# A change to a kernel

A Trainium2 kernel in raw Bass. Each change is traced through the code before it is run; then its result is given, and at the end why.

## The inputs

From the reference program:

~~~python
kernel_name = 'mk_hybrid_d1_jaxref_r8_0aa94e'
~~~

The reference program's inputs, by name, type and shape:

~~~text
L0_attn_a_x: float32 [4, 512, 256]
L0_attn_a_wq_down: float32 [192, 256]
L0_attn_a_wq_up: float32 [2048, 192]
L0_attn_a_wq_rope: float32 [1024, 192]
L0_attn_a_q_norm_w: float32 [192]
L0_attn_a_wkv_down: float32 [64, 256]
L0_attn_a_kv_norm_w: float32 [64]
L0_attn_a_wkv_up: float32 [4096, 64]
L0_attn_a_wk_rope: float32 [64, 256]
L0_attn_a_wo: float32 [256, 2048]
L0_attn_b_W_in: float32 [256, 256]
L0_attn_b_W_out: float32 [256, 256]
L0_attn_b_log_A: float32 [32, 8]
L0_attn_b_W_dt: float32 [32, 256]
L0_attn_b_b_dt: float32 [32]
L0_ffn_lut: float32 [16]
L0_ffn_gate_idx: int32 [688, 256]
L0_ffn_up_idx: int32 [688, 256]
L0_ffn_down_idx: int32 [256, 688]
~~~

## The kernel

This version passes the check below. Parts that the changes do not touch are left out, as marked.

~~~python
import concourse.bass as bass
from concourse import mybir
from contextlib import ExitStack
F32 = mybir.dt.float32
F32R = mybir.dt.float32r
BF16 = mybir.dt.bfloat16
I32 = mybir.dt.int32
ALU = mybir.AluOpType
ACT = mybir.ActivationFunctionType
P = 128
BATCH, SEQ, DIM = 4, 512, 256
TB = SEQ // P
CK = DIM // P
HEADS, NOPE, ROPE, DV = 16, 128, 64, 128
QR, KR = 192, 64
QB = QR - P
DOWN = QR + KR + ROPE
G = 4
UNITS = TB * (HEADS // G)
BLOCKS = (HEADS // G) * TB * (TB + 1) // 2
# ... lines 21 to 27 left out
SM_SCALE = float(NOPE + ROPE) ** -0.5
# ... lines 29 to 33 left out
def tile_of(n):
    return n // (HEADS // G)
def blocks_before(n):
    if n < 0:
        return blocks_before(UNITS + n) - blocks_before(UNITS)
    return sum(tile_of(m) + 1 for m in range(n))
def heads_per(n):
    return max(1, G // 2 ** tile_of(n))
def groups_before(n):
    if n < 0:
        return groups_before(UNITS + n) - groups_before(UNITS)
    return sum(G // heads_per(m) for m in range(n))
GROUPS = groups_before(UNITS)
def heads_through(k):
    if k < 0:
        return k + 1
    ends = [G * n + h for n in range(UNITS) for h in range(heads_per(n), G + 1, heads_per(n))]
    return ends[k]
def step_of(b, nb, step, n, *k):
    if 0 <= n < UNITS:
        step(b, n, *k)
    elif n >= UNITS and nb is not None:
        step(nb, n - UNITS, *k)
def free_after(e, sem, count):
    if not (isinstance(count, int) and count <= 0):
        e.wait_ge(sem, count)
# ... lines 60 to 70 left out
def build(nc, x_in, wq_down, wq_up, wq_rope, q_norm_w, wkv_down, kv_norm_w, wkv_up, wk_rope, wo,
# ... lines 72 to 74 left out
    with ctx:
# ... lines 76 to 89 left out
        cos2 = keep("cos2", [P, TB, ROPE], F32)
        sin2 = keep("sin2", [P, TB, ROPE], F32)
# ... lines 92 to 96 left out
        qn_a = keep("qn_a", [P, 1], F32)
        qn_b = keep("qn_b", [P, 1], F32)
        kvn = keep("kvn", [P, KR], F32)
# ... lines 100 to 103 left out
        scratch = keep("scratch", [P, 2 * G + 1], F32)
# ... lines 105 to 113 left out
        bias_m = keep("bias_m", [P, 2, G], F32)
        den = keep("den", [P, 2, G], F32)
        rden = keep("rden", [P, 2, G], F32)
# ... lines 117 to 121 left out
        wa_hi = r1("wa_hi", [P, HEADS, 2, KR], F32R)
        wa_lo = r1("wa_lo", [P, HEADS, 2, KR], F32R)
        wb_hi = r1("wb_hi", [P, HEADS, 2, KR], F32R)
        wb_lo = r1("wb_lo", [P, HEADS, 2, KR], F32R)
# ... lines 126 to 142 left out
        k_rot = r2("k_rot", [P, TB, ROPE], F32)
# ... lines 144 to 148 left out
        v_hl = r2("v_hl", [P, TB, 2, KR], F32R)
        prep_at = r2.at
        q_tok = r2("q_tok", [P, 2, G, P], F32)
        q_rot = r2("q_rot", [P, G, ROPE], F32)
        qt_hi = r2("qt_hi", [P, 2, G, P], F32R)
        qt_lo = r2("qt_lo", [P, 2, G, P], F32R)
        prob = r2("prob", [P, 2, G, SEQ], F32)
        late_at = r2.at
        pt_hi = r2("pt_hi", [P, 2, G, P], F32R)
        pt_lo = r2("pt_lo", [P, 2, G, P], F32R)
        o_a = r2("o_a", [P, 2, G, P], F32R)
        o_b = r2("o_b", [P, 2, G, P], F32R)
        r2f = Arena(nc, r2_at, r2_size)
        silu = r2f("silu", [P, 2, SEQ], F32)
        h_f = r2f("h_f", [P, 2, SEQ], F32)
        xp_hi = r2f("xp_hi", [P, CK, SEQ], F32R)
        xp_lo = r2f("xp_lo", [P, CK, SEQ], F32R)
        sp = r2f("sp", [P, CK, SEQ], F32)
        dts = r2f("dts", [P, CK, SEQ], F32)
        decay = r2f("decay", [P, CK, SEQ], F32)
        ys = r2f("ys", [P, CK, SEQ], F32)
        y_hi = r2f("y_hi", [P, CK, SEQ], F32R)
        y_lo = r2f("y_lo", [P, CK, SEQ], F32R)
        ssm_nat = nc.alloc_sbuf_tensor_at("ssm_nat", [P, 3, CK, DIM], F32, offset=r2_at)
        r2p = Arena(nc, prep_at, late_at - prep_at)
        wqr = r2p("wqr", [P, HEADS // 2, QR + QB], F32)
        dn_nat = r2p("dn_nat", [P, 3, DIM], F32)
        wkn = r2p("wkn", [P, HEADS, KR], F32)
        wv2 = nc.alloc_sbuf_tensor_at("wv2", [P, HEADS, 2, KR], F32, offset=late_at - 4 * G * SEQ)
        wo_t = nc.alloc_sbuf_tensor_at("wo_t", [P, HEADS, DIM], F32, offset=late_at)
        GC = GT * DIM // 11
        hot = r2("hot", [P, GC], F32)
        GU_CHUNKS, DN_CHUNKS = GT * DIM // GC, -(-CK * INTER // GC)
        bank = [nc.alloc_psum_tensor(f"bank{i}", [P, 512], F32) for i in range(8)]
        def sem(name):
            return ctx.enter_context(nc.semaphore(name))
        x_in_s = [sem(f"x_in{b}") for b in range(BATCH)]
        const_in, bias_in, ident_in, tables_in = sem("const_in"), sem("bias_in"), sem("ident_in"), sem("tables_in")
        dnat_in, ssm_in, wkn_in, wv_in, wqr_in, wo_in = (
            sem(n) for n in ("dnat_in", "ssm_in", "wkn_in", "wv_in", "wqr_in", "wo_in"))
        wqu_in = [sem(f"wqu_in{k}") for k in range(2)]
        gu_in, dn_in = sem("gu_in"), sem("dn_in")
        consts = sem("consts")
# ... lines 192 to 197 stand in the diff
        prep_mm, prep_act, prep_dve = sem("prep_mm"), sem("prep_act"), sem("prep_dve")
        ln_stats, ln_aggr, ln_ref, ln_norm = (
            sem(n) for n in ("ln_stats", "ln_aggr", "ln_ref", "ln_norm"))
        xt_mm, xt_hi_s, xt_lo_s = sem("xt_mm"), sem("xt_hi_s"), sem("xt_lo_s")
        dp_mm, dp_cp, sq, rms_ref, tok = (
            sem(n) for n in ("dp_mm", "dp_cp", "sq", "rms_ref", "tok"))
        at_mm, at_hi, at_lo = sem("at_mm"), sem("at_hi"), sem("at_lo")
        qa_mm, qa_cp, q_rope = sem("qa_mm"), sem("qa_cp"), sem("q_rope")
        qt_mm, qt_hi_s, qt_lo_s = sem("qt_mm"), sem("qt_hi_s"), sem("qt_lo_s")
        s_mm, s_max, s_exp = sem("s_mm"), sem("s_max"), sem("s_exp")
        recip_s, norm_a, norm_d = sem("recip_s"), sem("norm_a"), sem("norm_d")
        pt_mm, pt_hi_s, pt_lo_s, pv_mm = sem("pt_mm"), sem("pt_hi_s"), sem("pt_lo_s"), sem("pv_mm")
        o_hi_s, o_lo_s, y_mm = sem("o_hi_s"), sem("o_lo_s"), sem("y_mm")
        x_add = [sem(f"x_add{layer}") for layer in range(4)]
        class Ffn:
            def __init__(self, name):
                self.gu_mm, self.silu, self.hf, self.hhi, self.hlo, self.dn_mm = (
                    sem(name + n) for n in ("gu_mm", "silu", "hf", "hhi", "hlo", "dn_mm"))
        ffn = {1: Ffn("f1_"), 3: Ffn("f3_")}
        xp_mm, xp_hi_s, xp_lo_s, dt_mm = sem("xp_mm"), sem("xp_hi_s"), sem("xp_lo_s"), sem("dt_mm")
        sp_act, sp_relu, dt_sum, dec_s, scan_s = (
            sem(n) for n in ("sp_act", "sp_relu", "dt_sum", "dec_s", "scan_s"))
        y_hi_s, y_lo_s, so_mm = sem("y_hi_s"), sem("y_lo_s"), sem("so_mm")
        stored = sem("stored")
        block = ctx.enter_context(nc.Block())
        def t_down(c):
            def pe(e, o):
                for r, rows in ((0, P), (1, P), (2, ROPE)):
                    last = nc.tensor.transpose(o[:, r * P:r * P + rows], dn_nat[0:rows, r, c * P:(c + 1) * P],
                                               ident[0:rows, 0:rows])
                return last
            def act(e, o):
                return nc.scalar.copy(down_hi[:, c, :], o[:, 0:DOWN])
# ... lines 231 to 233 left out
        def split_scaled(o, hi, lo, s):
            def act(e, b):
                return nc.scalar.activation(hi, o(b), ACT.Copy, scale=s[:, 0:1])
            def dve(e, b):
                return nc.vector.scalar_tensor_tensor(out=lo, in0=o(b), scalar=s[:, 0:1],
                                                      in1=hi, op0=ALU.mult, op1=ALU.subtract)
            return act, dve
        def t_nope(part, k):
            hs = slice(8 * k, 8 * k + 8)
            hi, lo, s = ((wa_hi, wa_lo, qn_a), (wb_hi, wb_lo, qn_b))[part]
            def pe(e, o):
                for j in range(8):
                    last = nc.tensor.matmul(o[:, j * KR:(j + 1) * KR], wqu[:, 8 * k + j, part * P:(part + 1) * P],
# ... lines 247 to 250 left out
        def t_rope(part, k):
            hs = slice(8 * k, 8 * k + 8)
            hi, lo, s = ((wa_hi, wa_lo, qn_a), (wb_hi, wb_lo, qn_b))[part]
# ... lines 254 to 260 left out
        def t_wo_t(k):
# ... lines 262 to 267 left out
            def act(e, o):
                return nc.scalar.copy(wo_t[:, 2 * k, :], o[:, 0:DIM])
# ... lines 270 to 272 left out
        def t_ssm(j):
# ... lines 274 to 279 left out
            def act(e, o):
                return nc.scalar.copy(ssm_hi[:, j, :, :], o[:, :].rearrange("p (c n) -> p c n", c=CK))
# ... lines 282 to 285 left out
        def t_vo(k):
# ... lines 287 to 292 left out
            def act(e, o):
                nc.scalar.copy(wo_a[:, 2 * k:2 * k + 2, :], o[:, :].rearrange("p (h n) -> p h n", h=2))
                return nc.scalar.copy(wo_b[KR:P, 2 * k:2 * k + 2, :], o[KR:P, :].rearrange("p (h n) -> p h n", h=2))
            def dve(e, o):
                return nc.vector.tensor_tensor(wo_b[0:KR, 2 * k:2 * k + 2, :],
                                               o[0:KR, :].rearrange("p (h n) -> p h n", h=2),
                                               wo_a[0:KR, 2 * k:2 * k + 2, :], ALU.subtract)
            return pe, act, dve
        def t_gu(c, k):
# ... lines 302 to 309 left out
            def act(e, o):
                return nc.scalar.copy(gu_hi[:, c, c0:c1], o[:, 0:c1 - c0])
# ... lines 312 to 314 left out
        def t_dn(k):
# ... lines 316 to 324 left out
            def act(e, o):
                if not tail:
                    return nc.scalar.copy(dn_hi[:, 2 * k:2 * k + 2, :], o[:, :].rearrange("p (f n) -> p f n", f=2))
                nc.scalar.copy(dn_hi[:, 2 * k, :], o[:, 0:DIM])
                nc.scalar.copy(dn_hi[0:TAIL, FT, :], o[0:TAIL, DIM:2 * DIM])
                return nc.scalar.copy(dn_hi[UP0:UP0 + TAIL, FT, :], o[0:TAIL, DIM:2 * DIM])
# ... lines 331 to 358 left out
        def pe_tasks(e, k0, k1):
            for k in range(k0, k1):
# ... lines 361 to 367 left out
                free_after(e, prep_dve, bank_free(k))
# ... lines 369 to 385 left out
        def rsqrt_step(k, sem_, c0, v, r, t):
# ... lines 387 to 390 left out
            elif k == 1:
                last = e.tensor_scalar(r.bitcast(I32), t.bitcast(I32), -1.0, float(0x5F3759DF), ALU.mult, ALU.add)
            elif k % 3 == 2:
                last = e.tensor_tensor(t, r, r, ALU.mult)
            elif k % 3 == 0:
                last = e.scalar_tensor_tensor(out=t, in0=t, scalar=-0.5, in1=v, op0=ALU.mult, op1=ALU.mult)
            else:
                last = e.scalar_tensor_tensor(out=r, in0=t, scalar=1.5, in1=r, op0=ALU.add, op1=ALU.mult)
            last.then_inc(sem_, 1)
        LN_STEPS = TB + 1 + RSQRT + TB
        def ln_step(k, p, xb):
# ... lines 402 to 407 left out
            elif k == TB:
                e.wait_ge(ln_stats, p * TB + TB)
                e.wait_ge(ln_norm, p * TB)
                settle(2 * G)
# ... lines 412 to 417 left out
            elif k < LN_STEPS:
# ... lines 419 to 421 left out
                e.tensor_scalar(xn[:, t, :], rows(t), mv[:, t, 0:1], ln_r[:, t:t + 1],
                                ALU.subtract, ALU.mult).then_inc(ln_norm, 1)
# ... lines 424 to 431 left out
            e.wait_ge(xt_lo_s, 2 * p)
            for c in range(CK):
                for t in range(TB):
                    last = nc.tensor.transpose(xt_bank(p, c)[:, t * P:(t + 1) * P], xn[:, t, c * P:(c + 1) * P],
                                               ident[:, :])
                last.then_inc(xt_mm, 1)
        def act_xt(p):
            for c in range(CK):
                nc.scalar.wait_ge(xt_mm, 2 * p + c + 1)
                nc.scalar.copy(xt_hi[:, c, :], xt_bank(p, c)[:, :]).then_inc(xt_hi_s, 1)
        def dve_xt(p):
            for c in range(CK):
                nc.vector.wait_ge(xt_hi_s, 2 * p + c + 1)
                nc.vector.tensor_tensor(xt_lo[:, c, :], xt_bank(p, c)[:, :], xt_hi[:, c, :], ALU.subtract)\
                    .then_inc(xt_lo_s, 1)
        def wait_xt(e, p):
            e.wait_ge(xt_hi_s, 2 * p + 2)
            e.wait_ge(xt_lo_s, 2 * p + 2)
        def split_mm(o, pairs, start, stop):
            n = len(pairs)
            for k, (l_hi, l_lo, r_hi, r_lo) in enumerate(pairs):
                nc.tensor.matmul(o, l_hi, r_hi, start=start and k == 0, stop=False)
                nc.tensor.matmul(o, l_hi, r_lo, start=False, stop=False)
                last = nc.tensor.matmul(o, l_lo, r_hi, start=False, stop=stop and k == n - 1)
            return last
        def dve_x_add(layer, b, t, o):
            xr = x[:, bass.ds(b * TB + t, 1), :].rearrange("p a d -> p (a d)")
            nc.vector.tensor_tensor(xr, o[:, 0:DIM], xr, ALU.add).then_inc(x_add[layer], 1)
        def xp_bank(b, m):
            return bank[6 * (b % 2) + m]
# ... lines 462 to 467 stand in the diff
        primed = {
            "act": [qa_cp, s_exp, dec_s, y_hi_s, ffn[1].silu, ffn[3].silu],
            "dve": [tok, qt_lo_s, o_lo_s, dt_sum, scan_s, y_lo_s, sp_relu, ffn[1].hf, ffn[3].hf, *x_add],
            "pe": [at_mm, so_mm],
        }
        def prime(e, name):
            for s in primed[name]:
                e.sem_inc(s, 1)
        @block.sync
        def _(sp_):
            xr = x_in.rearrange("b (t p) d -> b p t d", p=P)
            outr = out.rearrange("b (t p) d -> b p t d", p=P)
            sp_.dma_start(ident[:, :], c_ident).then_inc(ident_in, 16)
            sp_.dma_start(x[:, 0:TB, :], xr[0]).then_inc(x_in_s[0], 16)
            sp_.dma_start(dn_nat[:, 0, :], wq_down[0:P, :]).then_inc(dnat_in, 16)
            sp_.dma_start(dn_nat[0:QB, 1, :], wq_down[P:QR, :]).then_inc(dnat_in, 16)
            sp_.dma_start(dn_nat[QB:QB + KR, 1, :], wkv_down[:, :]).then_inc(dnat_in, 16)
            wkr = wk_rope.rearrange("(r two) d -> two r d", two=2)
            for two in range(2):
                sp_.dma_start(dn_nat[32 * two:32 * two + 32, 2, :], wkr[two]).then_inc(dnat_in, 16)
            kvu = wkv_up.rearrange("(h two d) r -> two d h r", h=HEADS, two=2)
            sp_.dma_start(wkn[:, :, :], kvu[0]).then_inc(wkn_in, 16)
            qu = wq_up.rearrange("(h d) q -> d h q", h=HEADS)
            for k in range(2):
                sp_.dma_start(wqu[:, 8 * k:8 * k + 8, 0:QR], qu[:, 8 * k:8 * k + 8, :]).then_inc(wqu_in[k], 16)
            qrr = wq_rope.rearrange("(g hh r two) q -> hh two r g q", hh=2, two=2, r=ROPE // 2)
            for hh in range(2):
                for two in range(2):
                    rows = slice(64 * hh + 32 * two, 64 * hh + 32 * two + 32)
                    sp_.dma_start(wqr[rows, :, 0:QR], qrr[hh, two]).then_inc(wqr_in, 16)
# ... lines 498 to 520 left out
        def _(pool):
# ... lines 522 to 541 left out
            pool.wait_ge(const_in, 16 * 7)
# ... lines 543 to 548 left out
            for idx, w_flat in ((idx_gu[:, :, :].rearrange("p t d -> p (t d)"), w_gu[:, :, :].rearrange("p t d -> p (t d)")),
                                (idx_dn[:, :, :].rearrange("p c f -> p (c f)"), w_dn[:, :])):
                cols = idx.shape[1]
                for c in range(0, cols, GC):
                    n = min(GC, cols - c)
                    w = w_flat[:, c:c + n]
                    for v in range(LUT):
                        dst = hot[:, 0:n] if v else w
                        nc.gpsimd.tensor_scalar(dst, idx[:, c:c + n], float(v), lut[:, v:v + 1],
                                                ALU.is_equal, ALU.mult).then_inc(lut_hot, 1)
# ... lines 559 to 565 left out
        def _(act):
            prime(act, "act")
            act.dma_start(qn_a[:, :], q_norm_w[0:P].unsqueeze(1)).then_inc(const_in, 16)
            for k in range(2):
                act.dma_start(qn_b[k * QB:(k + 1) * QB, :], q_norm_w[P:QR].unsqueeze(1)).then_inc(const_in, 16)
            act.dma_start(kvn[:, :], kv_norm_w.unsqueeze(0).to_broadcast([P, KR])).then_inc(const_in, 16)
            act.dma_start(lut[:, :], lut_in.unsqueeze(0).to_broadcast([P, LUT])).then_inc(const_in, 16)
            for c in range(CK):
                act.dma_start(a_neg[:, c:c + 1], log_a.rearrange("h (e a) -> (h e) a", a=1)[c * P:(c + 1) * P, :])\
                    .then_inc(const_in, 16)
            act.wait_ge(consts, 1)
            nc.scalar.copy(warm[:, :], one[:, :])
            act.wait_ge(ident_in, 16)
            nc.scalar.copy(ident_r[:, :], ident[:, :]).then_inc(mask_ready, 1)
            def down_copy(b, t):
                act.wait_ge(dp_mm, b * TB + t + 1)
                if t == 0:
                    act.wait_ge(at_mm, 1 + 3 * b)
                    act.wait_ge(tok, 1 + 14 * b)
                nc.scalar.copy(cd[:, t, :], bank[2 + t % 2][:, 0:DOWN]).then_inc(dp_cp, 1)
                act.wait_ge(dp_cp, b * TB + t + 1)
                for k, (c0, c1) in enumerate(((0, QR), (QR, QR + KR))):
                    nc.scalar.activation(bank[2 + t % 2][:, c0:c1], cd[:, t, c0:c1], ACT.Square,
                                         scale=float(c1 - c0) ** -0.5, accum_out=ms[:, 2 * t + k:2 * t + k + 1])\
                        .then_inc(sq, 1)
            def feature_high(b, k):
                dst, src, _, _ = feature_major[k]
                act.wait_ge(at_mm, 1 + 3 * b + k + 1)
                nc.scalar.copy(dst, src).then_inc(at_hi, 1)
            def exp(b, n, h):
                o, c0, w = score_bank(n, h)
                act.wait_ge(s_max, b * GROUPS + groups_before(n) + h // heads_per(n) + 1)
                if h == 0:
                    free_after(act, pt_mm, b * BLOCKS + blocks_before(n - 1))
                nc.scalar.activation(prob[:, n % 2, h, 0:w], o[:, c0:c0 + w], ACT.Exp,
                                     bias=bias_m[:, n % 2, h:h + 1], scale=-1.0,
                                     accum_out=den[:, n % 2, h:h + 1]).then_inc(s_exp, 1)
# ... lines 603 to 610 stand in the diff
                nc.scalar.copy(qt_hi[:, n % 2, :, :].rearrange("p h d -> p (h d)"), bank[1][:, :])\
                    .then_inc(qt_hi_s, 1)
            def normalise(b, n, h):
                w = (tile_of(n) + 1) * P
                act.wait_ge(recip_s, 2 * (b * UNITS + n) + 1)
                nc.scalar.activation(prob[:, n % 2, h, 0:w], prob[:, n % 2, h, 0:w], ACT.Copy,
                                     scale=rden[:, n % 2, h:h + 1]).then_inc(norm_a, 1)
            def pt_high(b, n, j):
                if j > tile_of(n):
                    return
                c = blocks_before(n) + j
                act.wait_ge(pt_mm, b * BLOCKS + c + 1)
                free_after(act, pv_mm, b * BLOCKS + c - 1)
                nc.scalar.copy(pt_hi[:, c % 2, :, :].rearrange("p h d -> p (h d)"), bank[4 + c % 2][:, :])\
                    .then_inc(pt_hi_s, 1)
            def out_high(b, n):
                act.wait_ge(pv_mm, b * BLOCKS + blocks_before(n + 1))
                free_after(act, y_mm, b * UNITS + n - 1)
                nc.scalar.copy(o_a[:, n % 2, :, :].rearrange("p h d -> p (h d)"), bank[6][:, :])\
                    .then_inc(o_hi_s, 1)
                nc.scalar.copy(o_b[0:KR, n % 2, :, :].rearrange("p h d -> p (h d)"), bank[6][0:KR, :])\
                    .then_inc(o_hi_s, 1)
            def act_slot(s, b, nb):
                def do(step, n, *k):
                    step_of(b, nb, step, n, *k)
                do(normalise, s - 4, 1)
                do(exp, s - 3, 0)
                do(pt_high, s - 5, 3)
                do(qt_high, s - 2)
                do(exp, s - 3, 1)
                do(pt_high, s - 4, 0)
                do(out_high, s - 5)
                do(exp, s - 3, 2)
                do(pt_high, s - 4, 1)
                do(exp, s - 3, 3)
                if nb is not None and s in (8, 9):
                    down_copy(nb, 2 * (s - 8))
                    down_copy(nb, 2 * (s - 8) + 1)
                if nb is not None and s == 18:
                    feature_high(nb, 2)
                do(q_copy, s)
                if nb is not None and s == 10:
                    act_xt(nb + 1)
                if nb is not None and s == 15:
                    feature_high(nb, 0)
                    feature_high(nb, 1)
                do(normalise, s - 3, 0)
                do(pt_high, s - 4, 2)
            act_xt(0)
            act_tasks(act, D0, N0)
# ... lines 661 to 666 stand in the diff
            act_tasks(act, N0 + 1, W0)
            for k in range(3):
                feature_high(0, k)
            nc.scalar.activation(a_neg[:, :], a_neg[:, :], ACT.Exp).then_inc(a_exp, 1)
            act.wait_ge(tables_in, 16 * 3)
            nc.scalar.copy(mask_r[:, :], mask[:, :]).then_inc(mask_ready, 1)
            for s in range(LEAD):
                act_slot(s, 0, None)
                act_tasks(act, *early_tasks(s))
                if s == 3:
                    act_xt(1)
            with act.Fori(0, BATCH - 1) as b:
                for s in range(LEAD, UNITS + LEAD):
                    act_slot(s, b, b + 1)
            for s in range(LEAD, UNITS + DEPTH):
                act_slot(s, BATCH - 1, None)
            act.wait_ge(pads, 5)
            act_tasks(act, S0, F1)
            def ffn_act(layer):
                f = ffn[layer]
                n_gu = 2 * FT + 1
                with act.Fori(0, BATCH) as b:
                    def gate(m):
                        act.wait_ge(f.gu_mm, b * n_gu + 2 * m + 1)
                        if m >= 2:
                            act.wait_ge(f.hf, 1 + b * (FT + 1) + m - 1)
                        if m < FT:
                            nc.scalar.activation(silu[:, m % 2, :], bank[m % 2][:, :], ACT.Silu).then_inc(f.silu, 1)
                        else:
                            nc.scalar.activation(silu[UP0:UP0 + TAIL, m % 2, :], bank[m % 2][0:TAIL, :], ACT.Silu)\
                                .then_inc(f.silu, 1)
                    def high(m):
                        act.wait_ge(f.hf, 1 + b * (FT + 1) + m + 1)
                        rows = P if m < FT else TAIL
                        nc.scalar.copy(h_hi[0:rows, m, :], h_f[0:rows, m % 2, :]).then_inc(f.hhi, 1)
# ... lines 702 to 715 left out
            def xp_high(b):
                for m in range(CK):
                    act.wait_ge(xp_mm, CK * b + m + 1)
                    nc.scalar.copy(xp_hi[:, m, :], xp_bank(b, m)[:, :]).then_inc(xp_hi_s, 1)
# ... lines 720 to 730 left out
            def y_high(b):
                for m in range(CK):
                    act.wait_ge(scan_s, 1 + CK * b + m + 1)
                    act.wait_ge(so_mm, 1 + TB * b)
                    nc.scalar.copy(y_hi[:, m, :], ys[:, m, :]).then_inc(y_hi_s, 1)
# ... lines 736 to 748 left out
        def _(dve):
# ... lines 750 to 755 left out
            half = ROPE // 2
            TOKEN_STEPS = 1 + RSQRT + 2 * TB + 4
            def token_step(k, b):
                kr = cd[:, :, QR + KR:DOWN]
# ... lines 760 to 766 left out
                elif n < TB:
                    dve.wait_ge(rms_ref, c0 + RSQRT)
                    nc.vector.tensor_scalar(cd[:, n, 0:QR], cd[:, n, 0:QR], rms_r[:, 2 * n:2 * n + 1], None, ALU.mult)\
                        .then_inc(tok, 1)
                elif n < 2 * TB:
                    t = n - TB
                    nc.vector.scalar_tensor_tensor(out=cd[:, t, QR:QR + KR], in0=cd[:, t, QR:QR + KR],
                                                   scalar=rms_r[:, 2 * t + 1:2 * t + 2], in1=kvn[:, :],
                                                   op0=ALU.mult, op1=ALU.mult).then_inc(tok, 1)
                elif n < 2 * TB + 2:
                    a = slice(0, half) if n == 2 * TB else slice(half, ROPE)
                    o = slice(half, ROPE) if n == 2 * TB else slice(0, half)
                    nc.vector.tensor_tensor(k_rot[:, :, a], kr[:, :, o], sin2[:, :, a], ALU.mult).then_inc(tok, 1)
                elif n == 2 * TB + 2:
                    dve.wait_ge(tok, 1 + 14 * b + 10)
                    nc.vector.tensor_tensor(kr, kr, cos2[:, :, :], ALU.mult).then_inc(tok, 1)
                elif n == 2 * TB + 3:
                    dve.wait_ge(tok, 1 + 14 * b + 11)
                    nc.vector.tensor_tensor(kr, kr, k_rot[:, :, :], ALU.add).then_inc(tok, 1)
            def split_values(b):
                kv = cd[:, :, QR:QR + KR]
                nc.vector.tensor_copy(v_hl[:, :, 0, :], kv).then_inc(tok, 1)
                dve.wait_ge(tok, 1 + 14 * b + 13)
                nc.vector.tensor_tensor(v_hl[:, :, 1, :], kv, v_hl[:, :, 0, :], ALU.subtract).then_inc(tok, 1)
            def feature_low(b, k):
                dst_hi, src, dst, hi = feature_major[k]
                dve.wait_ge(at_hi, 3 * b + k + 1)
                nc.vector.tensor_tensor(dst, src, hi, ALU.subtract).then_inc(at_lo, 1)
            def row_max(b, n, h):
                hp = heads_per(n)
                if h % hp:
                    return
                o, _, w = score_bank(n, h)
                dve.wait_ge(s_mm, b * GROUPS + groups_before(n) + h // hp + 1)
                free_after(dve, s_exp, 1 + b * HEADS * TB + G * (n - 2) + h + hp)
                nc.vector.tensor_reduce(out=bias_m[:, n % 2, h:h + hp],
                                        in_=o[:, 0:hp * w].rearrange("p (h k) -> p h k", h=hp),
# ... lines 804 to 820 stand in the diff
                dve.wait_ge(qt_hi_s, b * UNITS + n + 1)
                free_after(dve, s_mm, b * GROUPS + groups_before(n - 1))
                nc.vector.tensor_tensor(qt_lo[:, n % 2, :, :].rearrange("p h d -> p (h d)"), bank[1][:, :],
                                        qt_hi[:, n % 2, :, :].rearrange("p h d -> p (h d)"), ALU.subtract)\
                    .then_inc(qt_lo_s, 1)
            def recip(b, n, k):
                dve.wait_ge(s_exp, 1 + b * HEADS * TB + G * n + 2 * k + 2)
                free_after(dve, (norm_a, norm_d)[k], b * 2 * UNITS + 2 * (n - 1))
                nc.vector.reciprocal(rden[:, n % 2, 2 * k:2 * k + 2], den[:, n % 2, 2 * k:2 * k + 2])\
                    .then_inc(recip_s, 1)
            def normalise(b, n, h):
                w = (tile_of(n) + 1) * P
                dve.wait_ge(recip_s, 2 * (b * UNITS + n) + 2)
                nc.vector.tensor_scalar(prob[:, n % 2, h, 0:w], prob[:, n % 2, h, 0:w],
                                        rden[:, n % 2, h:h + 1], None, ALU.mult).then_inc(norm_d, 1)
            def pt_low(b, n, j):
                if j > tile_of(n):
                    return
                c = blocks_before(n) + j
                dve.wait_ge(pt_hi_s, b * BLOCKS + c + 1)
                free_after(dve, pv_mm, b * BLOCKS + c - 1)
                nc.vector.tensor_tensor(pt_lo[:, c % 2, :, :].rearrange("p h d -> p (h d)"), bank[4 + c % 2][:, :],
                                        pt_hi[:, c % 2, :, :].rearrange("p h d -> p (h d)"), ALU.subtract)\
                    .then_inc(pt_lo_s, 1)
            def out_low(b, n):
                dve.wait_ge(o_hi_s, 2 * (b * UNITS + n) + 2)
                nc.vector.tensor_tensor(o_b[KR:P, n % 2, :, :].rearrange("p h d -> p (h d)"), bank[6][0:KR, :],
                                        o_a[0:KR, n % 2, :, :].rearrange("p h d -> p (h d)"), ALU.subtract)\
                    .then_inc(o_lo_s, 1)
            def add_output(b, n):
                if n % (HEADS // G) == HEADS // G - 1:
                    dve.wait_ge(y_mm, b * UNITS + n + 1)
                    dve_x_add(0, b, tile_of(n), bank[7])
            def dve_slot(s, b, nb, early=(0, 0)):
                def do(step, n, *k):
                    step_of(b, nb, step, n, *k)
                def between(k):
                    if nb is None:
                        return
                    if s in (8, 9):
                        if s == 8 and k == 0:
                            dve.wait_ge(x_add[0], 1 + b * TB)
                        ln_step(GAPS * (s - 8) + k, nb + 1, (nb + 1) % BATCH)
                    if s in (10, 11):
                        token_step(GAPS * (s - 10) + k, nb)
                if s >= 2:
                    dve_tasks(dve, *early)
                do(recip, s - 3, 0)
                between(0)
                do(pt_low, s - 4, 1)
                between(1)
                do(add_output, s - 6)
                between(2)
                do(recip, s - 3, 1)
                between(3)
                if nb is not None and s == 18:
                    feature_low(nb, 2)
                do(row_max, s - 2, 0)
                between(4)
                do(normalise, s - 3, 2)
                between(5)
# ... lines 882 to 887 stand in the diff
                between(7)
                do(row_max, s - 2, 1)
                between(8)
                if nb is not None and s == 10:
# ... lines 892 to 898 stand in the diff
                do(qt_low, s - 1)
                between(11)
                do(row_max, s - 2, 2)
                between(12)
                do(pt_low, s - 3, 0)
                do(row_max, s - 2, 3)
# ... lines 905 to 911 stand in the diff
                token_step(k, 0)
            dve_tasks(dve, N0 + 2, W0)
            for k in range(3):
                feature_low(0, k)
            split_values(0)
            dve.wait_ge(a_exp, 1)
            nc.vector.tensor_scalar(a_neg[:, :], a_neg[:, :], -1.0, None, ALU.mult).then_inc(a_ready, 1)
            for s in range(LEAD):
                dve_slot(s, 0, None, early_tasks(s))
                if s == 1:
                    dve.wait_ge(x_in_s[1], 16)
                    dve_ln(1, 1)
                if s == 3:
                    dve_xt(1)
            for b in range(2, BATCH):
                dve.wait_ge(x_in_s[b], 16)
            with dve.Fori(0, BATCH - 1) as b:
                for s in range(LEAD, UNITS + LEAD):
                    dve_slot(s, b, b + 1)
            for s in range(LEAD, UNITS + DEPTH):
                dve_slot(s, BATCH - 1, None)
            dve.wait_ge(y_mm, BATCH * UNITS)
            nc.vector.memset(h_hi[32:64, FT, :].bitcast(F32), 0.0).then_inc(pads, 1)
            nc.vector.memset(dn_hi[32:64, FT, :].bitcast(F32), 0.0).then_inc(pads, 1)
            for r0 in (32, 64):
                nc.vector.memset(dn_lo[r0:min(2 * r0, UP0 + TAIL), FT, :].bitcast(F32), 0.0).then_inc(pads, 1)
            dve.wait_ge(pads, 5)
            dve_tasks(dve, S0, F1)
            def ffn_dve(layer):
                f = ffn[layer]
                n_gu = 2 * FT + 1
                dve.wait_ge(x_add[layer - 1], 1 + BATCH * TB)
                with dve.Fori(0, BATCH) as b:
# ... lines 945 to 948 left out
                    for m in range(FT + 1):
# ... lines 950 to 955 left out
                        if m < FT:
                            nc.vector.tensor_tensor(h_f[:, m % 2, :], bank[2 + m % 2][:, :], silu[:, m % 2, :],
                                                    ALU.mult).then_inc(f.hf, 1)
                        else:
                            nc.vector.tensor_tensor(h_f[0:TAIL, m % 2, :], bank[m % 2][UP0:UP0 + TAIL, :],
                                                    silu[UP0:UP0 + TAIL, m % 2, :], ALU.mult).then_inc(f.hf, 1)
# ... lines 962 to 988 left out
            def scan(b):
                dve.wait_ge(y_hi_s, 1 + CK * b)
                dve.wait_ge(y_lo_s, 1 + CK * b)
                for m in range(CK):
                    dve.wait_ge(dec_s, 1 + CK * b + m + 1)
                    nc.vector.tensor_tensor_scan(ys[:, m, :], decay[:, m, :], xp_bank(b, m)[:, :], 0.0,
                                                 ALU.mult, ALU.add).then_inc(scan_s, 1)
# ... lines 996 to 1024 left out
                    dt_relu(b)
                if b:
                    y_low(b - 1)
                if b < BATCH:
                    dve_xt(BATCH * 2 + b + 1)
                if b:
                    for t in range(TB):
                        dve.wait_ge(so_mm, 1 + TB * (b - 1) + t + 1)
                        dve_x_add(2, b - 1, t, xp_bank(b - 1, t % 2))
            ffn_dve(3)
        @block.tensor
        def _(pe):
            prime(pe, "pe")
            pe.wait_ge(ident_in, 16)
            pe_xt(0)
            pe_tasks(pe, D0, N0)
            def down(b, t):
                tt = slice(t * P, (t + 1) * P)
                split_mm(bank[2 + t % 2][:, 0:DOWN],
                         [(xt_hi[:, c, tt], xt_lo[:, c, tt], down_hi[:, c, :], down_lo[:, c, :])
                          for c in range(CK)], True, True).then_inc(dp_mm, 1)
            def to_features(b, k):
                _, o, _, _ = feature_major[k]
                c0, c1 = ((0, P), (P, QR), (QR, DOWN))[k]
                for t in range(TB):
                    last = nc.tensor.transpose(o[:, t * P:(t + 1) * P], cd[:, t, c0:c1], ident[:, :])
                last.then_inc(at_mm, 1)
            def q_up(b, n):
                tt = slice(tile_of(n) * P, (tile_of(n) + 1) * P)
                g = n % (HEADS // G)
# ... lines 1055 to 1060 stand in the diff
                o = bank[0][:, :]
                nc.tensor.matmul(o, qa_hi[:, tt], w(wa_hi), start=True, stop=False)
                nc.tensor.matmul(o, qa_hi[:, tt], w(wa_lo), start=False, stop=False)
                nc.tensor.matmul(o, qa_lo[:, tt], w(wa_hi), start=False, stop=False)
                nc.tensor.matmul(o, qb_hl[:, tt], w(wb_hi), start=False, stop=False)
# ... lines 1066 to 1071 stand in the diff
                last.then_inc(qt_mm, 1)
            def scores(b, n, h):
                hp = heads_per(n)
                if h % hp:
                    return
                o, _, w = score_bank(n, h)
                k = groups_before(n) + h // hp
                if h == 0:
                    pe.wait_ge(qt_hi_s, b * UNITS + n + 1)
                    pe.wait_ge(qt_lo_s, 1 + b * UNITS + n + 1)
                if h == 0 and n == 0:
                    pe.wait_ge(at_hi, 3 * b + 3)
                    pe.wait_ge(at_lo, 3 * b + 3)
                free_after(pe, s_exp, 1 + b * HEADS * TB + heads_through(k - 2))
                for j in range(hp):
                    c0, c1 = j * w, (j + 1) * w
                    split_mm(o[:, c0:c1],
                             [(qt_hi[:, n % 2, h + j, :], qt_lo[:, n % 2, h + j, :], kt_hi[:, 0:w], kt_lo[:, 0:w])],
                             True, False)
                    last = nc.tensor.matmul(o[:, c1 - P:c1], ident_r[:, :], mask_r[:, :], start=False, stop=True)
                last.then_inc(s_mm, 1)
            def p_transpose(b, n, j):
                if j > tile_of(n):
                    return
                c = blocks_before(n) + j
                if j == 0:
                    pe.wait_ge(norm_a, b * 2 * UNITS + 2 * n + 2)
                    pe.wait_ge(norm_d, b * 2 * UNITS + 2 * n + 2)
                free_after(pe, pt_lo_s, b * BLOCKS + c - 1)
                for h in range(G):
# ... lines 1102 to 1104 left out
            def values(b, n, j):
# ... lines 1106 to 1108 left out
                if j == 0:
                    pe.wait_ge(o_lo_s, 1 + b * UNITS + n)
# ... lines 1111 to 1119 left out
            def project(b, n):
                g = n % (HEADS // G)
                pe.wait_ge(o_hi_s, 2 * (b * UNITS + n) + 2)
                pe.wait_ge(o_lo_s, 1 + b * UNITS + n + 1)
                if g == 0:
                    pe.wait_ge(x_add[0], 1 + b * TB + tile_of(n))
                for h in range(G):
                    nc.tensor.matmul(bank[7][:, 0:DIM], o_a[:, n % 2, h, :], wo_a[:, g * G + h, :],
                                     start=g == 0 and h == 0, stop=False)
                    last = nc.tensor.matmul(bank[7][:, 0:DIM], o_b[:, n % 2, h, :], wo_b[:, g * G + h, :],
                                            start=False, stop=g == HEADS // G - 1 and h == G - 1)
                last.then_inc(y_mm, 1)
            def pe_slot(s, b, nb):
                def do(step, n, *k):
                    step_of(b, nb, step, n, *k)
# ... lines 1135 to 1138 left out
                if nb is not None and s == 16:
                    pe.wait_ge(at_lo, 3 * nb + 2)
                do(q_transpose, s - 2)
                if nb is not None and s == 11:
                    pe.wait_ge(xt_lo_s, 2 * nb + 4)
                do(p_transpose, s - 4, 0)
                do(values, s - 5, 2)
                if nb is not None and s in (9, 10):
                    pe.wait_ge(sq, 2 * nb * TB + 4 * (s - 8))
                do(scores, s - 3, 2)
                do(values, s - 5, 3)
                do(q_up, s)
                do(scores, s - 3, 3)
                do(p_transpose, s - 4, 1)
                do(project, s - 6)
                do(p_transpose, s - 4, 2)
                if nb is not None and s in (8, 9):
                    wait_xt(pe, nb)
                    for k in range(2):
                        pe.wait_ge(s_exp, 1 + b * HEADS * TB + G * (s - 3) + 2 * k + 2)
                        down(nb, 2 * (s - 8) + k)
                    pe.wait_ge(sq, 2 * nb * TB + 4 * (s - 8) + 2)
                if nb is not None and s == 18:
                    pe.wait_ge(s_exp, 1 + b * HEADS * TB + G * UNITS - 1)
                    to_features(nb, 2)
                do(scores, s - 2, 0)
                if nb is not None and s == 10:
                    pe.wait_ge(pt_lo_s, b * BLOCKS + blocks_before(s - 3))
                    pe_xt(nb + 1)
                if nb is not None and s == 15:
# ... lines 1169 to 1174 stand in the diff
            pe.wait_ge(prep_act, N0)
            pe.wait_ge(prep_dve, N0)
            down(0, 0)
            down(0, 1)
            pe_tasks(pe, N0, N0 + 1)
            for t in (2, 3):
                pe.wait_ge(sq, 2 * (t - 1))
                down(0, t)
            pe_tasks(pe, N0 + 1, W0)
            pe.wait_ge(prep_act, W0)
            pe.wait_ge(prep_dve, W0)
            pe.wait_ge(sq, 2 * TB)
            pe.wait_ge(tok, 1 + 12)
            for k in range(3):
                to_features(0, k)
            for s in range(LEAD):
                if s == 5:
                    wait_xt(pe, 1)
                if s == 6:
                    pe.wait_ge(prep_act, S0)
                    pe.wait_ge(prep_dve, S0)
                if s == 2:
                    pe.wait_ge(mask_ready, 2)
                pe_slot(s, 0, None)
                pe_tasks(pe, *early_tasks(s))
                if s == 3:
                    pe.wait_ge(prep_dve, S0)
                    pe_xt(1)
            with pe.Fori(0, BATCH - 1) as b:
                for s in range(LEAD, UNITS + LEAD):
                    pe_slot(s, b, b + 1)
            for s in range(LEAD, UNITS + DEPTH):
# ... lines 1207 to 1289 left out
def _constants(np):
# ... lines 1291 to 1293 left out
    inv = (1.0 / np.float32(10000.0) ** (np.arange(0, ROPE, 2, dtype=np.float32) / np.float32(ROPE))).astype(np.float32)
    ang = np.outer(np.arange(SEQ, dtype=np.float32), inv).astype(np.float32)
    c, s = np.cos(ang), np.sin(ang)
    cos2 = np.concatenate([c, c], 1).reshape(TB, P, ROPE).transpose(1, 0, 2)
    sin2 = np.concatenate([-s, s], 1).reshape(TB, P, ROPE).transpose(1, 0, 2)
# ... lines 1299 to 1315 left out
~~~

## The check

Each version is built for the chip and then run in the instruction-level simulator with its race detector on. The run must end, and the outputs must be finite and agree with the reference within bounds. A version can fail by a data race, a semaphore race, a deadlock, NaN or inf, wrong values, a read of memory that it has not written, or a refusal by the build. The simulator fills memory that was never written with NaN and refuses most reads of bytes that still belong to an earlier tile.

## Change 1, to the kernel above

~~~diff
--- before.py
+++ after.py
@@ -192,6 +192,7 @@
         pads = sem("pads")
         a_exp, a_ready = sem("a_exp"), sem("a_ready")
         idx_ready = sem("idx_ready")
+        qn_ready = sem("qn_ready")
         mask_ready = sem("mask_ready")
         qu_dup, qr_dup, v_dup = sem("qu_dup"), sem("qr_dup"), sem("v_dup")
         lut_hot, lut_sum = sem("lut_hot"), sem("lut_sum")
@@ -462,6 +463,8 @@
         def score_bank(n, h):
             w, k = (tile_of(n) + 1) * P, h // heads_per(n)
             return bank[2 + (groups_before(n) + k) % 2], h % heads_per(n) * w, w
+        def heads(o):
+            return o[:, :].rearrange("p (h d) -> p h d", h=G)
         feature_major = ((qa_hi[:, :], bank[0][:, :], qa_lo[:, :], qa_hi[:, :]),
                          (qb_hl[0:QB, :], bank[1][0:QB, :], qb_hl[QB:P, :], qb_hl[0:QB, :]),
                          (kt_hi[:, :], bank[2][:, :], kt_lo[:, :], kt_hi[:, :]))
@@ -603,8 +606,7 @@
             def q_copy(b, n):
                 act.wait_ge(qa_mm, b * UNITS + n + 1)
                 free_after(act, qt_mm, b * UNITS + n - 1)
-                nc.scalar.mul(q_tok[:, n % 2, :, :].rearrange("p h d -> p (h d)"), bank[0][:, :], -SM_SCALE)\
-                    .then_inc(qa_cp, 1)
+                nc.scalar.copy(q_tok[:, n % 2, :, 0:KR], heads(bank[0])[:, :, 0:KR]).then_inc(qa_cp, 1)
             def qt_high(b, n):
                 act.wait_ge(qt_mm, b * UNITS + n + 1)
                 free_after(act, s_mm, b * GROUPS + groups_before(n - 1))
@@ -661,6 +663,9 @@
             down_copy(0, 0)
             down_copy(0, 1)
             act.wait_ge(const_in, 16 * 7)
+            for qn in (qn_a, qn_b):
+                nc.scalar.mul(qn[:, :], qn[:, :], -SM_SCALE).then_inc(qn_ready, 1)
+            act.wait_ge(qn_ready, 2)
             act_tasks(act, N0, N0 + 1)
             down_copy(0, 2)
             down_copy(0, 3)
@@ -804,17 +809,17 @@
                                         axis=mybir.AxisListType.X, op=ALU.min).then_inc(s_max, 1)
             def rope_q(b, n):
                 i = tile_of(n)
-                q = q_tok[:, n % 2, :, ROPE:2 * ROPE]
+                q, raw = q_tok[:, n % 2, :, KR:P], heads(bank[0])[:, :, KR:P]
                 cs = cos2[:, i:i + 1, :].to_broadcast([P, G, ROPE])
                 s0 = sin2[:, i:i + 1, 0:half].to_broadcast([P, G, half])
                 s1 = sin2[:, i:i + 1, half:ROPE].to_broadcast([P, G, half])
                 k = b * 4 * UNITS + 4 * n
-                dve.wait_ge(qa_cp, 1 + b * UNITS + n + 1)
+                dve.wait_ge(qa_mm, b * UNITS + n + 1)
+                free_after(dve, qt_mm, b * UNITS + n - 1)
+                nc.vector.tensor_tensor(q, raw, cs, ALU.mult).then_inc(q_rope, 1)
                 free_after(dve, q_rope, k)
-                nc.vector.tensor_tensor(q_rot[:, :, 0:half], q[:, :, half:ROPE], s0, ALU.mult).then_inc(q_rope, 1)
-                nc.vector.tensor_tensor(q_rot[:, :, half:ROPE], q[:, :, 0:half], s1, ALU.mult).then_inc(q_rope, 1)
-                dve.wait_ge(q_rope, k + 2)
-                nc.vector.tensor_tensor(q, q, cs, ALU.mult).then_inc(q_rope, 1)
+                nc.vector.tensor_tensor(q_rot[:, :, 0:half], raw[:, :, half:ROPE], s0, ALU.mult).then_inc(q_rope, 1)
+                nc.vector.tensor_tensor(q_rot[:, :, half:ROPE], raw[:, :, 0:half], s1, ALU.mult).then_inc(q_rope, 1)
                 dve.wait_ge(q_rope, k + 3)
                 nc.vector.tensor_tensor(q, q, q_rot[:, :, :], ALU.add).then_inc(q_rope, 1)
             def qt_low(b, n):
@@ -882,6 +887,7 @@
                 do(normalise, s - 3, 3)
                 between(6)
                 if nb is not None and s == 15:
+                    do(rope_q, s)
                     feature_low(nb, 0)
                     feature_low(nb, 1)
                 do(pt_low, s - 4, 2)
@@ -892,7 +898,8 @@
                     dve_xt(nb + 1)
                 do(pt_low, s - 4, 3)
                 between(9)
-                do(rope_q, s)
+                if nb is None or s != 15:
+                    do(rope_q, s)
                 if s < 2:
                     dve_tasks(dve, *early)
                 between(10)
@@ -905,7 +912,7 @@
                 do(out_low, s - 4)
                 if nb is not None and s == 19:
                     split_values(nb)
-            dve.wait_ge(const_in, 16 * 7)
+            dve.wait_ge(qn_ready, 2)
             dve_tasks(dve, N0, N0 + 2)
             dve.wait_ge(tables_in, 16 * 3)
             for k in range(TOKEN_STEPS):
@@ -1055,6 +1062,7 @@
                 def w(m):
                     return m[:, g * G:(g + 1) * G, :, :].rearrange("p h a r -> p (h a r)")
                 pe.wait_ge(qa_cp, 1 + b * UNITS + n)
+                free_after(pe, q_rope, 4 * (b * UNITS + n) - 1)
                 if n == 0:
                     pe.wait_ge(at_hi, 3 * b + 2)
                     pe.wait_ge(at_lo, 3 * b + 2)
@@ -1066,6 +1074,7 @@
                 nc.tensor.matmul(o, qb_hl[:, tt], w(wb_lo), start=False, stop=True).then_inc(qa_mm, 1)
             def q_transpose(b, n):
                 pe.wait_ge(q_rope, 4 * (b * UNITS + n + 1))
+                pe.wait_ge(qa_cp, 1 + b * UNITS + n + 1)
                 pe.wait_ge(qt_lo_s, 1 + b * UNITS + n)
                 for h in range(G):
                     last = nc.tensor.transpose(bank[1][:, h * P:(h + 1) * P], q_tok[:, n % 2, h, :], ident[:, :])
@@ -1169,6 +1178,7 @@
                     pe.wait_ge(tok, 1 + 14 * nb + 12)
                     pe.wait_ge(qt_lo_s, 1 + b * UNITS + UNITS - 2)
                     pe.wait_ge(qa_cp, 1 + b * UNITS + UNITS)
+                    pe.wait_ge(q_rope, 4 * (b * UNITS + UNITS) - 1)
                     to_features(nb, 0)
                     to_features(nb, 1)
             wait_xt(pe, 0)
~~~

### Trace

1. Hunks in order.
 - New semaphore `qn_ready`.
 - New helper `heads(o)`: a [P, 4, 128] view of a bank.
 - `q_copy` (ACT) copies only columns 0:64 of each head from bank[0] to `q_tok`, unscaled.
 - ACT multiplies `qn_a` and `qn_b` by `-SM_SCALE` in place, two increments of `qn_ready`, then waits for 2.
 - `rope_q` (DVE) reads columns 64:128 of bank[0] directly, with waits on `qa_mm`, `qt_mm`, `q_rope`.
 - `rope_q` moves earlier in slot 15 when `nb` is set; the late call is guarded.
 - DVE waits `qn_ready` 2 instead of `const_in` 112.
 - PE `q_up`, `q_transpose` and the slot-15 block gain waits on `q_rope` or `qa_cp`.

2. Operands. `heads(bank[0])[:, :, 0:KR]` is [P,4,64]; `q_tok[:, n % 2, :, 0:KR]` is [P,4,64]. `KR:P` is 64:128, the same columns as the old `ROPE:2*ROPE`. The three DVE products take one PSUM input (`raw`) and one SBUF broadcast, so the limit of one PSUM tensor input (the Trainium skill, "PSUM — Partial Sum Buffer") holds. All are fp32. Together ACT and DVE write all 128 columns per head before the transpose.

3. Does the scale reach every q column exactly once? bank[0] is the sum of five products with `wa_*` and `wb_*`. `t_nope` and `t_rope` both name `s` as `qn_a` or `qn_b`, and `split_scaled` uses `s` for both hi and lo. Rotation is linear, so scaling before it is equivalent. The old `mul` is gone, so no double scaling. The body of `t_rope` is left out; its unpacking of `s` is printed. The sign stays negative, as `exp` with `scale=-1.0` and the min reduction expect.

4. Are the scaled norms ready in time? ACT waits `const_in` 16*7: qn_a 1, qn_b 2, kvn 1, lut 1, a_neg 2, which is 7. It multiplies, then waits for 2 before `act_tasks(act, N0, N0 + 1)`. DVE waits for 2 at the place where it formerly waited for the constants, before its own N0 tasks. `kvn` reaches DVE through ACT's own const wait and the increment that follows. Circular start? ACT first needs `dp_mm` 1 and 2; PE's `down(0,0)` needs `prep_dve` N0, which comes from tasks before DVE's new wait. No cycle appears in the printed lines.

5. `q_rope` counts. Unit n of batch b has k = 64b+4n. The raw reads make k+1, k+2, k+3 and the add makes k+4. Unit 0, b=0: the free waits get -1 and 0 and are skipped. The add waits for 3. `q_up(1)` waits 4*1-1 = 3: all raw reads of unit 0. `q_up(7)` waits 27, the third step of unit 6. For batch 1 unit 0 it waits 63, the raw reads of unit 15. This and `qa_cp` 1+16b+n cover both readers of bank[0] before PE overwrites it.

6. Can the wait for k, now after the product that makes k+1, be met wrongly? If product n could finish ahead of add n-1, value k would not prove the add done. Both are DVE instructions; the skill gives that queue as strict FIFO and says the next op does not start until the pipe empties. All increments come from this one engine in order, so k still includes the add. `q_rot` is protected from its last reader.

7. `q_tok` slot reuse. Slot n%2 was last transposed at unit n-2, which makes `qt_mm` n-1. DVE waits exactly 16b+n-1 and ACT does too. The same-slot add of unit n-2 precedes its transpose, so the new first product is ordered behind it. `q_transpose` waits `q_rope` 4(n+1) and, separately, `qa_cp` 1+n+1, counting the primed 1. Both halves are complete. `rope_q` no longer waits for ACT; the latter wait covers ACT's half, and it is present.

8. In-place addition: `q` is written at k+1, `q_rot` at k+2 and k+3, and the add follows `wait_ge(q_rope, k + 3)`. The same-engine read after write is guarded.

9. Deadlock at a usual slot, 10. PE slot 11's `q_up(11)` needs `rope_q(10)`'s third step in DVE slot 10. Before it DVE needs `row_max(8,1)` and, at s = 10, `dve_xt`, fed by `pe_xt` of PE slot 10 and `act_xt`. ACT's `act_xt` follows `q_copy(10)`, which needs only `q_up(10)`. The place of `scores(s-3,1)` is in left-out lines 1135-1138, ahead of `q_transpose` if there. `row_max(8,2)` comes after `rope_q`, so `scores(8,2)` in PE slot 11 causes no circle.

10. Slot 15 with `nb`. PE's `to_features(nb,0)` overwrites bank[0] and waits `q_rope` 64(b+1)-1. DVE's `feature_low(nb,0)` waits on its result through `at_hi`. If `rope_q(15)` stayed late, that would be a cycle; the added `do(rope_q, s)` before `feature_low` closes it. The early call needs `qa_mm` for unit 15, from `q_up(15)` in PE slot 15. That needs `rope_q(14)` (DVE slot 14, before `row_max(12,2)`) and PE's `scores(12,2)`, which needs `exp(12,0)`, fed by DVE slot 14. `recip(12,1)` ahead of the early call needs `exp(12,3)`, fed by `scores(12,3)`, right after `q_up(15)`. `row_max(13,0)` needs `scores(13,0)`, which stands before the PE slot-15 block. `qt_mm` 14 comes from `q_transpose(13)`, earlier in PE slot 15. No cycle.

11. Is unit 15 run exactly once? With `nb`, the early call runs and the guard skips the late one. For the last batch `nb is None`, the late call runs and the PE block is absent. For s of 16 and above with `nb`, `step_of` turns to the next batch; with None it does nothing.

12. Slots 0 and 1: `rope_q` precedes the early tasks on DVE and `q_up` precedes `pe_tasks` on PE. At later prologue slots the DVE tasks of slot s pair with PE tasks after `q_up(s)`; `q_up(s+1)` then waits for `rope_q(s)`. No circle there.

13. Bank conflict? Both `q_copy` and `rope_q` start from `qa_mm`, so ACT and DVE can read bank[0] on all partitions at once, in disjoint columns. Before, `qa_cp` kept DVE off that bank. The skill says two engines reading one bank × quadrant together raise PSUM_COLLISION on the chip, reads against reads included. No line orders these two in every slot. The bytes are only read, however, so no ordinary memory race exists; the verdict depends on whether the simulator's detector counts read-read overlap. That stays the one open suspicion.

14. Weighing. Counts, slot reuse, scale placement and the slot-15 order all close. The riskiest new access is DVE's read of bank[0]: its overwrite is closed by `free_after(pe, q_rope, 4 * (b * UNITS + n) - 1)` and by the slot-15 wait. The unordered ACT and DVE reads are a hazard on silicon but change no data in a model that flags only conflicts with a write. The forecast is a pass, with a bank conflict report as the main alternative.

Verdict before the run: it passes the check (chance of passing: 72 in 100).

### Result

The version failed with a data race.

~~~text
PsumBankConflict: PSUM bank conflict (core 0): Activation READ(bank0) and the earlier DVE READ(bank0) both use PSUM bank 0, partitions 0-31, and nothing orders them: the earlier instruction is DVE instruction #71 and engine Activation is only synchronized with DVE instructions through #64.
Prior Instruction I-3225 : DVE TensorTensor out=[dt.float32@q_rot_113_set+32:[[256, 128], [64, 4], [1, 32]]] in=[dt.float32@bank0_set+64:[[512, 128], [128, 4], [1, 32]], dt.float32@sin2_61_set+32:[[256, 128], [0, 4], [1, 32]]] op=AluOpType.mult  update:S[q_rope]++1
Current Instruction I-1395 : ACT TensorCopy wait:S[qa_mm]>=1 out=[dt.float32@q_tok_112_set:[[1024, 128], [128, 4], [1, 64]]] in=[dt.float32@bank0_set:[[512, 128], [128, 4], [1, 64]]]  update:S[qa_cp]++1
~~~

## Trying a fix

Step 13 found it: the third `rope_q` product (DVE #71) and `q_copy`, waiting `qa_mm>=1`, share bank 0; Activation knows DVE through #64. DVE must follow `qa_cp`; the opposite order would deadlock from slot 16, where `pt_low(s-4,3)` precedes `rope_q` and needs ACT's next slot.

~~~diff
--- before.py
+++ after.py
@@ -815,5 +815,5 @@
                 s1 = sin2[:, i:i + 1, half:ROPE].to_broadcast([P, G, half])
                 k = b * 4 * UNITS + 4 * n
-                dve.wait_ge(qa_mm, b * UNITS + n + 1)
+                dve.wait_ge(qa_cp, 1 + b * UNITS + n + 1)
                 free_after(dve, qt_mm, b * UNITS + n - 1)
                 nc.vector.tensor_tensor(q, raw, cs, ALU.mult).then_inc(q_rope, 1)
~~~

With the primed 1, the count names unit n's copy, which itself follows `qa_mm`, so all three DVE reads come after ACT's. Later writes still wait on `q_rope`. The new risk is a circle at the early slot-15 call, but `q_copy(15)` follows `exp(12,3)`, which `recip(12,1)` already needs, and precedes `feature_high`. A fault in left-out slot lines, hidden by the early stop, remains possible; a pass is likelier. Chance of passing: 86 in 100.

The patched version passed the check.

The run confirms that DVE's wait on `qa_cp` orders the two readers of bank 0 and brings no deadlock or second fault in this check; the patched version was not run on a chip. It cures the fault and gives up only the overlap of the two reads: direct reading, the half copy and the moved scale remain. The deadlock of the opposite order rests on the printed slots, and no run tested it. By those slots it would come before slot 16, already in slot 2: there the early `dve_tasks` precede `rope_q` on DVE and wait for the `act_tasks` that follow `q_copy` on ACT; in slot 10 with `nb` set, `dve_xt` likewise precedes `rope_q` on DVE and waits for `act_xt`, which follows `q_copy` on ACT. In slot 12 `pt_low(s-4,2)` likewise precedes `rope_q` and waits for a `pt_high` that follows `q_copy`.

## Why change 1 failed

"PSUM — Partial Sum Buffer" states the rule that decides the case: two engines on one bank × quadrant at once collide, reads against reads and disjoint columns included. Before the change `rope_q` read only SBUF, behind ACT's copy, so ACT alone read that bank after `q_up`. A chip would be harmed if the reads overlap: error 1004 and mostly wrong data for the colliding readers.

The trace in hindsight. Step 13 found the exact pair and cited the rule, then set it aside with "The bytes are only read, however, so no ordinary memory race exists". Step 14 assumed "a model that flags only conflicts with a write". Nothing printed supports that, and the check reports such a bank conflict as a data race. Step 13 also says that `qa_cp` formerly kept DVE off the bank; in the old kernel DVE did not read bank[0] in `rope_q` at all.

Step 6 rested on "the next op does not start until the pipe empties". The VectorE page warns that this is no data-visibility fence. For the count of `q_rope`, the in-order queue and increments are what help. Step 7 does not need that order: the wait on `qt_mm` puts the new product behind the transpose of unit n-2, which itself waited for that unit's add. Step 9 says that `q_copy(10)` needs only `q_up(10)`; it also waits for `qt_mm`, from `q_transpose(8)` earlier in PE slot 10, which closes no circle. The patched version keeps these lines, so they were no fault for this check. The counts in step 5 recheck: 27 for `q_up(7)`, 63 for batch 1 unit 0.

To carry over. When a change makes a second engine read or write a PSUM bank in a quadrant that another engine uses, find the wait that orders the two engines against each other in both directions; a shared wait on the producing matmul does not, and disjoint columns or read-only access do not excuse it.
